# A change to a kernel

A Trainium2 kernel in Tile. Each change is traced through the code before it is run; then its result is given, and at the end why.

## The inputs

From the reference program:

~~~python
kernel_name = 'mk_decoder_preln_d1_seqx_r4_6cbac6'
~~~

The reference program's inputs, by name, type and shape:

~~~text
x: float32 [4, 512, 256]
ctx_1024: float32 [4, 1601, 256]
mask_BxSxS2_bk1: bool [4, 512, 1601]
L0_attn_W_in: float32 [1024, 256]
L0_attn_W_conv: float32 [512, 1, 4]
L0_attn_b_conv: float32 [512]
L0_attn_W_x: float32 [32, 512]
L0_attn_W_dt: float32 [512, 512]
L0_attn_b_dt: float32 [512]
L0_attn_W_out: float32 [256, 512]
L0_attn_A_log: float32 [512, 16]
L0_attn_D: float32 [512]
L0_xattn_Wq: float32 [256, 256]
L0_xattn_bq: float32 [256]
L0_xattn_Wk: float32 [256, 256]
L0_xattn_bk: float32 [256]
L0_xattn_Wv: float32 [256, 256]
L0_xattn_bv: float32 [256]
L0_xattn_Wo: float32 [256, 256]
L0_xattn_bo: float32 [256]
L0_ffn_Wg: float32 [8, 256]
L0_ffn_W1: float32 [8, 704, 256]
L0_ffn_W2: float32 [8, 704, 256]
L0_ffn_W3: float32 [8, 256, 704]
~~~

## The kernel

This version passes the check below.

~~~python
from contextlib import ExitStack
import concourse.bass as bass
import concourse.tile as tile
from concourse import mybir
from concourse.bass import IndirectOffsetOnAxis
F32 = mybir.dt.float32
FPR = mybir.dt.float32r
BF = mybir.dt.bfloat16
U8 = mybir.dt.uint8
I32 = mybir.dt.int32
U32 = mybir.dt.uint32
AF = mybir.ActivationFunctionType
ALU = mybir.AluOpType
AX = mybir.AxisListType
PSUM = bass.MemoryType.PSUM
DRAM = bass.MemoryType.DRAM
MULT, ADD, SUB, MAX, MIN = ALU.mult, ALU.add, ALU.subtract, ALU.max, ALU.min
NB, S, D, DI, NS = 4, 512, 256, 512, 16
CK, WIN = 1601, 512
NE, H = 8, 704
T = NB * S
CAP, NTL = 640, 5
XGR = 2048
ROW = D + 2
EPS = 1e-5
NEG = -1.0e9
C_BCONV, C_WCONV, C_ALOG, C_D, C_BDT, C_BQ, C_BK, C_BV, C_END = 0, 4, 20, 84, 88, 92, 94, 96, 98
def body(tc, x, ctx, mask, small, bo, winT, wdtT, wxB, woutT, wqT, wkT, wv, woT, wgT, w12, w3, out):
    nc = tc.nc
    V, G, A, P, SP = nc.vector, nc.gpsimd, nc.scalar, nc.tensor, nc.sync
    main = ExitStack()
    dp = main.enter_context(tc.tile_pool(name="dram", bufs=1, space=DRAM))
    x2d = dp.tile([T, D], F32, name="x2d")
    xg = dp.tile([NE * XGR, ROW], F32, name="xg")
    bd = dp.tile([NB, NS, S], F32, name="bd")
    const = main.enter_context(tc.tile_pool(name="const", bufs=1))
    def ct(shape, dt, name):
        return const.tile(shape, dt, tag=name, name=name)
    phF, phS = ExitStack(), ExitStack()
    sb = phF.enter_context(tc.tile_pool(name="sb", bufs=1, side="right"))
    ss = phS.enter_context(tc.tile_pool(name="ss", bufs=1, side="left"))
    psm = phF.enter_context(tc.tile_pool(name="psm", bufs=3, space=PSUM))
    pst = phF.enter_context(tc.tile_pool(name="pst", bufs=2, space=PSUM))
    psb = phS.enter_context(tc.tile_pool(name="psb", bufs=3, space=PSUM))
    def wt(shape, name, pool=ss):
        return pool.tile(shape, F32, tag=name, name=name)
    A.preload_act_table_set("natural_log_exp_and_others")
    xt, xf = {}, {}
    def load_x(b, to, name):
        to[b] = sb.tile([128, 4, D], F32, tag="xt", bufs=3, name=f"{name}{b}")
        SP.dma_start(to[b], x[b * S:(b + 1) * S, :].rearrange("(c p) d -> p c d", p=128))
    load_x(0, xt, "xa")
    sm = ct([128, C_END], F32, "sm")
    SP.dma_start(sm, small)
    w_in0 = ss.tile([128, 4, 2, 128], F32, tag="a", bufs=4, name="w_in0")
    SP.dma_start(w_in0, winT[0:4].rearrange("j p c m -> p j c m"))
    w_xB = wt([128, 4, 16], "w_xB")
    SP.dma_start(w_xB, wxB)
    w_dt0 = ss.tile([128, 4, 4, 128], F32, tag="a", bufs=4, name="w_dt0")
    SP.dma_start(w_dt0, wdtT.rearrange("j p c m -> p j c m"))
    w_out = wt([128, 4, D], "w_out", sb)
    w_q = ct([128, 2, D], F32, "w_q")
    w_k = ct([128, 2, D], F32, "w_k")
    w_g = ct([128, 2, NE], F32, "w_g")
    ident = ct([128, 128], F32, "ident")
    G.memset(ident, 1.0)
    G.affine_select(ident, ident, [[-1, 128]], ALU.is_equal, 0.0, base=0, channel_multiplier=1)
    half = ct([128, 4], F32, "half")
    G.memset(half, -0.5)
    negA = ct([128, 4, NS], F32, "negA")
    A.activation(negA.rearrange("p a b -> p (a b)"), sm[:, C_ALOG:C_ALOG + 64], AF.Exp)
    V.tensor_scalar(negA.rearrange("p a b -> p (a b)"), negA.rearrange("p a b -> p (a b)"), -1.0, None, MULT)
    flags = ct([128, 24], F32, "flags")
    G.memset(flags, 0.0)
    ones_bf = ct([128, 128], BF, "ones_bf")
    G.memset(ones_bf, 1.0)
    tri_bf = ct([128, 128], BF, "tri_bf")
    G.affine_select(tri_bf, ones_bf, [[1, 128]], ALU.is_gt, 0.0, base=0, channel_multiplier=-1)
    negi_bf = ct([128, 128], BF, "negi_bf")
    G.memset(negi_bf, NEG)
    G.affine_select(negi_bf, negi_bf, [[-1, 128]], ALU.is_equal, 0.0, base=0, channel_multiplier=1)
    iota8 = ct([128, 8], F32, "iota8")
    G.iota(iota8, [[1, 8]], base=0, channel_multiplier=0, allow_small_or_imprecise_dtypes=True)
    base8 = ct([128, 8], F32, "base8")
    G.iota(base8, [[XGR, 8]], base=0, channel_multiplier=0, allow_small_or_imprecise_dtypes=True)
    tokid = ct([128, 16], I32, "tokid")
    G.iota(tokid, [[128, 16]], base=0, channel_multiplier=1)
    kc1 = ct([128, 13], F32, "kc1")
    G.iota(kc1, [[-128, 13]], base=2048, channel_multiplier=-1, allow_small_or_imprecise_dtypes=True)
    kc2 = ct([128, 13], F32, "kc2")
    G.iota(kc2, [[128, 13]], base=1, channel_multiplier=1, allow_small_or_imprecise_dtypes=True)
    macc = ct([128, NE], BF, "macc")
    G.memset(macc, 0.0)
    wvo = ct([128, 2, D], F32, "wvo")
    bob = ct([128, D], F32, "bob")
    def cp(eng, o, i):
        if eng == "a":
            A.activation(o, i, AF.Identity)
        elif eng == "v":
            V.tensor_copy(o, i)
        else:
            G.tensor_copy(o, i)
    def mm_ps(name):
        return psm.tile([128, 512], F32, tag="mm", name=name)
    def tp_ps(name):
        return pst.tile([128, 512], F32, tag="tp", name=name)
    def prefill():
        fill = ss.tile([128, NTL, ROW], F32, tag="u", bufs=2, name="fill")
        G.memset(fill, 0.0)
        for j in range(NTL):
            G.iota(fill[:, j, D + 1:D + 2].bitcast(I32), [[0, 1]], base=T + j * 128, channel_multiplier=1)
        for e in range(NE):
            SP.dma_start(xg[e * XGR:e * XGR + CAP, :].rearrange("(j p) d -> p j d", p=128), fill)
        SP.dma_start(out[T:T + CAP, :].rearrange("(j p) d -> p j d", p=128), fill[:, :, 0:D])
    def prep_w():
        wvt = sb.tile([128, 2, D], F32, tag="fx", bufs=5, name="wvt")
        SP.dma_start(wvt, wv)
        wot = sb.tile([128, 2, D], F32, tag="fx", bufs=5, name="wot")
        SP.dma_start(wot, woT)
        bor = sb.tile([1, D], F32, tag="bor", name="bor")
        SP.dma_start(bor, bo)
        onesr = sb.tile([1, 128], F32, tag="onesr", name="onesr")
        G.memset(onesr, 1.0)
        ps = mm_ps("ps_wvo")
        for j in range(2):
            for c in range(2):
                P.matmul(ps[:, j * D:(j + 1) * D], wvt[:, c, j * 128:(j + 1) * 128], wot[:, c, :],
                         start=c == 0, stop=c == 1)
        cp("v", wvo.rearrange("p a b -> p (a b)"), ps)
        bvb = sb.tile([128, 2, 128], F32, tag="p", bufs=2, name="bvb")
        for c in range(2):
            V.tensor_copy(bvb[:, c, :], sm[:, C_BV + c:C_BV + c + 1].to_broadcast([128, 128]))
        ps = mm_ps("ps_bo")
        for c in range(2):
            P.matmul(ps[:, 0:D], bvb[:, c, :], wot[:, c, :], start=c == 0, stop=False)
        P.matmul(ps[:, 0:D], onesr, bor, start=False, stop=True)
        cp("v", bob, ps[:, 0:D])
    def rstd_of(var, n):
        t = sb.tile([128, n], F32, tag=f"rs{n}", bufs=3, name="rs")
        V.tensor_scalar(t, var, EPS, None, ADD)
        r = sb.tile([128, n], F32, tag=f"rr{n}", bufs=3, name="rr")
        G.tensor_tensor(r, t, half[:, 0:n], ALU.pow)
        return r
    def stats(mv, src):
        st = sb.tile([128, 6], F32, tag="st", bufs=3, name="st")
        V.bn_stats(st, src)
        V.bn_aggr(mv, st)
    st8 = {}
    ZHOLD = True
    def a_steps(b, part="A"):
        d = st8.setdefault(b, {})
        xn = {}
        def s_ln():
            mv = sb.tile([128, 4, 2], F32, tag="mv2", bufs=2, name=f"mv1{b}")
            for tt in range(4):
                stats(mv[:, tt, :], xt[b][:, tt, :])
            r = rstd_of(mv[:, :, 1], 4)
            for tt in range(4):
                xn[tt] = sb.tile([128, D], F32, tag="xn", bufs=4, name=f"xn{b}_{tt}")
                V.tensor_scalar(xn[tt], xt[b][:, tt, :], mv[:, tt, 0:1], r[:, tt:tt + 1], SUB, MULT)
        def s_tp():
            d["xnT"] = sb.tile([128, 2, S], F32, tag="fx", bufs=5, name=f"xnT{b}")
            for c in range(2):
                ps = tp_ps(f"ps_xnT{b}{c}")
                for tt in range(4):
                    P.transpose(ps[:, tt * 128:(tt + 1) * 128], xn[tt][:, c * 128:(c + 1) * 128], ident)
                cp("a" if c else "v", d["xnT"][:, c, :], ps)
        def s_in(j):
            def f():
                if j == 0:
                    d["xs"] = ss.tile([128, 4, S], F32, tag="xs", bufs=1, name=f"xs{b}")
                if j == 4:
                    d["sr"] = ss.tile([128, 4, S], F32, tag="sr", bufs=1, name=f"sr{b}")
                if b == 0 and j < 4:
                    w_in = w_in0[:, j]
                else:
                    w_in = ss.tile([128, 2, 128], F32, tag="w_in", bufs=3, name=f"w_in{b}{j}")
                    SP.dma_start(w_in, winT[j])
                ps = mm_ps(f"ps_in{b}{j}")
                for c in range(2):
                    P.matmul(ps, w_in[:, c, :], d["xnT"][:, c, :], start=c == 0, stop=c == 1)
                if j >= 4:
                    cp("a", d["sr"][:, j - 4, :], ps)
                else:
                    o = d["xs"][:, j, :]
                    w = C_WCONV + 4 * j
                    A.activation(o, ps, AF.Identity, bias=sm[:, C_BCONV + j:C_BCONV + j + 1], scale=sm[:, w + 3:w + 4])
                    for s in range(1, 4):
                        V.scalar_tensor_tensor(o[:, s:], ps[:, 0:S - s], sm[:, w + 3 - s:w + 4 - s], o[:, s:], MULT, ADD)
            return f
        def s_silu():
            for t in ([d["xs"]] if b < NB else []) + ([st8[b - 1]["sr"]] if b else []):
                f = t.rearrange("p a b -> p (a b)")
                A.activation(f, f, AF.Silu)
            tc.keep_in_program_order(A.preload_act_table_set("natural_log_exp_and_others"))
        def s_B():
            ps = mm_ps(f"ps_B{b}")
            for k in range(4):
                P.matmul(ps[0:NS, :], w_xB[:, k, :], d["xs"][:, k, :], start=k == 0, stop=k == 3)
            bT = ss.tile([NS, S], F32, tag="bT", bufs=1, name=f"bT{b}")
            cp("v", bT, ps[0:NS, :])
            SP.dma_start(bd[b], bT)
            d["B"] = ss.tile([128, 4, NS], F32, tag="B", bufs=2, name=f"B{b}")
            ps = tp_ps(f"ps_Bt{b}")
            for tt in range(4):
                P.transpose(ps[:, tt * NS:(tt + 1) * NS], bT[:, tt * 128:(tt + 1) * 128], ident[0:NS, 0:NS])
            cp("v", d["B"].rearrange("p a b -> p (a b)"), ps[:, 0:64])
        def s_dt(h):
            def f():
                if h == 0:
                    d["dt"] = ss.tile([128, 4, S], F32, tag="dt", bufs=2, name=f"dt{b}")
                    d["u"] = ss.tile([128, 4, S], F32, tag="u", bufs=2, name=f"u{b}")
                for i in range(2):
                    j = 2 * h + i
                    if b == 0:
                        w_dt = w_dt0[:, j]
                    else:
                        w_dt = ss.tile([128, 4, 128], F32, tag="w_dt", bufs=2, name=f"w_dt{b}{j}")
                        SP.dma_start(w_dt, wdtT[j])
                    ps = mm_ps(f"ps_dt{b}{j}")
                    for k in range(4):
                        P.matmul(ps, w_dt[:, k, :], d["xs"][:, k, :], start=k == 0, stop=k == 3)
                    bj = sm[:, C_BDT + j:C_BDT + j + 1]
                    V.tensor_scalar(d["dt"][:, j, :], ps, bj, 40.0, ADD, MIN)
                    if ZHOLD:
                        d[f"psz{j}"] = ps
                    else:
                        A.activation(d["u"][:, j, :], ps, AF.Identity, bias=bj)
            return f
        def s_sp(h):
            def f():
                z = d["u"][:, 2 * h:2 * h + 2, :].rearrange("p a b -> p (a b)")
                t = d["dt"][:, 2 * h:2 * h + 2, :].rearrange("p a b -> p (a b)")
                xs = d["xs"][:, 2 * h:2 * h + 2, :].rearrange("p a b -> p (a b)")
                A.activation(t, t, AF.Exp)
                A.activation(t, t, AF.Ln, bias=1.0)
                if ZHOLD:
                    for j in (2 * h, 2 * h + 1):
                        o = d["dt"][:, j, :]
                        V.scalar_tensor_tensor(o, d[f"psz{j}"], sm[:, C_BDT + j:C_BDT + j + 1], o, ADD, MAX)
                else:
                    V.tensor_tensor(t, t, z, MAX)
                V.tensor_tensor(z, t, xs, MULT)
            return f
        def s_uT(h):
            def f():
                if h == 0:
                    d["uT"] = ss.tile([128, 4, DI], F32, tag="uT", bufs=1, name=f"uT{b}")
                for q in range(2):
                    ps = tp_ps(f"ps_uT{b}{h}{q}")
                    for i in range(2):
                        for j in range(2):
                            tt = 2 * q + i
                            P.transpose(ps[:, (2 * i + j) * 128:(2 * i + j + 1) * 128], d["u"][:, 2 * h + j, tt * 128:(tt + 1) * 128], ident)
                    cp("a" if q else "v", d["uT"][:, 2 * q:2 * q + 2, h * 256:(h + 1) * 256], ps.rearrange("p (a b) -> p a b", a=2))
            return f
        if part == "R":
            return [s_in(j) for j in range(4, 8)]
        if b == NB:
            return [s_silu]
        return [s_ln, s_tp] + [s_in(j) for j in range(4)] + [s_silu, s_B] + [
            s_dt(0), s_sp(0), s_dt(1), s_sp(1), s_uT(0), s_uT(1)]
    PATHS = ["BABBABBABBBBBBBB"] * 3 + ["BABABABABABABABA"]
    BENG = "a"
    cnt = [0]
    S1N = 5
    ACC = "dddddddddddddddd"
    def s_n(b, n):
        d = st8[b]
        if n == S1N:
            a = d["S1"] = ss.tile([128, 4, S], F32, tag="S1", bufs=1, name=f"S1{b}")
        else:
            a = ss.tile([128, 4, S], F32, tag="a", bufs=4, name=f"a{b}_{n}")
        if PATHS[b][n] == "A":
            for j in range(4):
                A.activation(a[:, j, :], d["dt"][:, j, :], AF.Exp, scale=negA[:, j, n:n + 1])
            bt = []
            for tt in range(4):
                t = ss.tile([128, DI], F32, tag="bt", bufs=4, name=f"bt{b}_{n}_{tt}")
                eng = BENG[cnt[0] % len(BENG)]
                cnt[0] += 1
                sc = d["B"][:, tt, n:n + 1]
                if eng == "a":
                    A.activation(t, d["uT"][:, tt, :], AF.Copy, scale=sc)
                elif eng == "g":
                    G.tensor_scalar(t, d["uT"][:, tt, :], sc, 1.0, MULT, MULT)
                else:
                    V.tensor_scalar(t, d["uT"][:, tt, :], sc, None, MULT)
                bt.append(t)
            for j in range(4):
                ps = psb.tile([128, 512], F32, tag="b", name=f"ps_b{b}_{n}_{j}")
                for tt in range(4):
                    P.transpose(ps[:, tt * 128:(tt + 1) * 128], bt[tt][:, j * 128:(j + 1) * 128], ident)
                V.tensor_tensor_scan(a[:, j, :], a[:, j, :], ps, 0.0, MULT, ADD)
        else:
            bb = ss.tile([128, S], F32, tag="bb", bufs=2, name=f"bb{b}_{n}")
            SP.dma_start(bb, bd[b, n:n + 1, :].partition_broadcast(128))
            G.tensor_tensor(a, d["u"], bb.unsqueeze(1).to_broadcast([128, 4, S]), MULT)
            for j in range(4):
                ps = psb.tile([128, 512], F32, tag="b", name=f"ps_b{b}_{n}_{j}")
                A.activation(ps, d["dt"][:, j, :], AF.Exp, scale=negA[:, j, n:n + 1])
                V.tensor_tensor_scan(a[:, j, :], ps, a[:, j, :], 0.0, MULT, ADD)
        if n == 0:
            d["S"] = ss.tile([128, 4, S], F32, tag="S", bufs=2, name=f"S{b}")
            for j in range(4):
                V.scalar_tensor_tensor(d["S"][:, j, :], d["xs"][:, j, :], sm[:, C_D + j:C_D + j + 1], a[:, j, :], MULT, ADD)
        else:
            def flat(t):
                return t.rearrange("p a b -> p (a b)")
            def acc(eng, o, i):
                if eng == "d":
                    G.dma_start(o, i, accum_op=ADD)
                else:
                    {"g": G, "v": V}[eng].tensor_tensor(o, o, i, ADD)
            if n != S1N:
                acc(ACC[n], flat(d["S1" if n % 2 and n > S1N else "S"]), flat(a))
            if n == NS - 1 and b < NB - 1:
                acc("d", flat(d["S"]), flat(d["S1"]))
    k0 = []
    def windows():
        cs = sb.tile([128, NB, 13], F32, tag="cs", name="cs")
        for b in range(NB):
            mk = ss.tile([128, 4, CK + 3], U8, tag="a", bufs=4, name=f"mk{b}")
            G.memset(mk[:, :, CK:], 1)
            SP.dma_start(mk[:, :, 0:CK], mask[b * S:(b + 1) * S, :].rearrange("(c p) k -> p c k", p=128))
            mi = mk.bitcast(I32)
            for i, j in ((0, 1), (2, 3), (0, 2)):
                V.tensor_tensor(mi[:, i, :], mi[:, i, :], mi[:, j, :], ALU.bitwise_and)
            mb = ss.tile([128, 13 * 128], BF, tag="a", bufs=4, name=f"mb{b}")
            G.memset(mb[:, CK:], 1.0)
            A.activation(mb[:, 0:CK], mk[:, 0, 0:CK], AF.Copy)
            ps = tp_ps(f"ps_cnt{b}")
            for kc in range(13):
                P.matmul(ps[:, kc:kc + 1], mb[:, kc * 128:(kc + 1) * 128], ones_bf[:, 0:1], start=True, stop=True)
            V.tensor_copy(cs[:, b, :], ps[:, 0:13])
        t = sb.tile([128, 2, NB, 13], F32, tag="kt", name="kt")
        for i, kc in enumerate((kc1, kc2)):
            V.scalar_tensor_tensor(t[:, i, :, :], cs, 127.5, kc.unsqueeze(1).to_broadcast([128, NB, 13]), ALU.is_lt, MULT)
        m = sb.tile([128, 2 * NB], F32, tag="km", name="km")
        V.tensor_reduce(m, t.rearrange("p a b c -> p (a b) c"), AX.X, MAX)
        r = sb.tile([1, 4, NB], F32, tag="kr", name="kr")
        for h in range(2):
            ps = tp_ps(f"ps_k{h}")
            for i in range(NB):
                P.transpose(ps[0:1, i * 128:(i + 1) * 128], m[:, h * NB + i:h * NB + i + 1], ident)
            V.tensor_reduce(r[:, h, :], ps[0:1, :].rearrange("p (a b) -> p a b", a=NB), AX.X, MAX)
        V.tensor_scalar(r[:, 2, :], r[:, 0, :], -1.0, 2048.0, MULT, ADD)
        V.tensor_scalar(r[:, 2, :], r[:, 2, :], float(CK - WIN), None, MIN)
        V.tensor_tensor(r[:, 3, :], r[:, 1, :], r[:, 2, :], SUB)
        V.tensor_scalar(flags[0:1, 0:NB], r[:, 3, :], WIN + 0.5, None, ALU.is_gt)
        ki = sb.tile([1, NB], I32, tag="ki", name="ki")
        V.tensor_copy(ki, r[:, 2, :])
        for b in range(NB):
            k0.append(nc.values_load(ki[0:1, b:b + 1], min_val=0, max_val=CK - WIN,
                                     engines=[mybir.EngineType.SP, mybir.EngineType.Pool]))
    def k_steps(b):
        L = []
        d = st8.setdefault(b, {})
        def s_win():
            d["cx"] = sb.tile([128, 4, D], F32, tag="fx", bufs=5, name=f"cx{b}")
            SP.dma_start(d["cx"], ctx[b, bass.ds(k0[b], WIN), :].rearrange("(c p) d -> p c d", p=128))
            d["mw"] = sb.tile([128, 4, WIN], BF, tag="mw", name=f"mw{b}")
            G.dma_start(d["mw"], mask[b * S:(b + 1) * S, bass.ds(k0[b], WIN)].rearrange("(c p) k -> p c k", p=128))
        def s_cT():
            d["cxT"] = sb.tile([128, 2, WIN], F32, tag="fx", bufs=5, name=f"cxT{b}")
            for c in range(2):
                ps = tp_ps(f"ps_cxT{b}{c}")
                for kc in range(4):
                    P.transpose(ps[:, kc * 128:(kc + 1) * 128], d["cx"][:, kc, c * 128:(c + 1) * 128], ident)
                cp("a" if c else "v", d["cxT"][:, c, :], ps)
        def s_K(j):
            def f():
                if j == 0:
                    d["KT"] = sb.tile([128, 2, WIN], F32, tag="KT", name=f"KT{b}")
                ps = mm_ps(f"ps_K{b}{j}")
                for c in range(2):
                    P.matmul(ps, w_k[:, c, j * 128:(j + 1) * 128], d["cxT"][:, c, :], start=c == 0, stop=c == 1)
                A.activation(d["KT"][:, j, :], ps, AF.Identity, bias=sm[:, C_BK + j:C_BK + j + 1])
            return f
        def s_V(h):
            def f():
                if h == 0:
                    d["VT"] = sb.tile([128, 4, D], F32, tag="VT", name=f"VT{b}")
                ps = mm_ps(f"ps_V{b}{h}")
                for i in range(2):
                    kc = 2 * h + i
                    for c in range(2):
                        P.matmul(ps[:, i * D:(i + 1) * D], d["cxT"][:, c, kc * 128:(kc + 1) * 128], wvo[:, c, :],
                                 start=c == 0, stop=c == 1)
                V.tensor_tensor(d["VT"][:, 2 * h:2 * h + 2, :], ps.rearrange("p (a b) -> p a b", a=2),
                                bob.unsqueeze(1).to_broadcast([128, 2, D]), ADD)
            return f
        L += [s_win, s_cT] + [s_K(0), s_K(1), s_V(0), s_V(1)]
        return L
    def f_steps(b):
        L = []
        d = st8[b]
        def s_y(j):
            def f():
                if b == NB - 1:
                    V.tensor_tensor(d["S"][:, j, :], d["S"][:, j, :], d["S1"][:, j, :], ADD)
                V.tensor_tensor(d["S"][:, j, :], d["S"][:, j, :], d["sr"][:, j, :], MULT)
            return f
        def s_out(tt):
            def f():
                if tt == 0:
                    d["mv2"] = sb.tile([128, 4, 2], F32, tag="mv2", bufs=2, name=f"mv2{b}")
                ps = mm_ps(f"ps_out{b}{tt}")
                for j in range(4):
                    P.matmul(ps[:, 0:D], d["S"][:, j, tt * 128:(tt + 1) * 128], w_out[:, j, :], start=j == 0, stop=j == 3)
                x2 = xf[b][:, tt, :]
                V.tensor_tensor(x2, ps[:, 0:D], x2, ADD)
                r0 = b * S + tt * 128
                SP.dma_start(x2d[r0:r0 + 128, :], x2)
                stats(d["mv2"][:, tt, :], x2)
            return f
        def s_ln2():
            r = rstd_of(d["mv2"][:, :, 1], 4)
            for tt in range(4):
                d[f"x2n{tt}"] = sb.tile([128, D], F32, tag="xn", bufs=4, name=f"x2n{b}{tt}")
                V.tensor_scalar(d[f"x2n{tt}"], xf[b][:, tt, :], d["mv2"][:, tt, 0:1], r[:, tt:tt + 1], SUB, MULT)
        def s_tp():
            d["x2T"] = sb.tile([128, 2, S], F32, tag="fx", bufs=5, name=f"x2T{b}")
            for c in range(2):
                ps = tp_ps(f"ps_x2T{b}{c}")
                for tt in range(4):
                    P.transpose(ps[:, tt * 128:(tt + 1) * 128], d[f"x2n{tt}"][:, c * 128:(c + 1) * 128], ident)
                cp("a" if c else "v", d["x2T"][:, c, :], ps)
        def s_Q(j):
            def f():
                if j == 0:
                    d["QT"] = sb.tile([128, 2, S], F32, tag="fx", bufs=5, name=f"QT{b}")
                ps = mm_ps(f"ps_Q{b}{j}")
                for c in range(2):
                    P.matmul(ps, w_q[:, c, j * 128:(j + 1) * 128], d["x2T"][:, c, :], start=c == 0, stop=c == 1)
                A.activation(d["QT"][:, j, :], ps, AF.Identity, bias=sm[:, C_BQ + j:C_BQ + j + 1])
            return f
        def s_sc(qt):
            def f():
                ps = mm_ps(f"ps_s{b}{qt}")
                for c in range(2):
                    P.matmul(ps, d["QT"][:, c, qt * 128:(qt + 1) * 128], d["KT"][:, c, :], start=c == 0, stop=False)
                P.matmul(ps, negi_bf, d["mw"][:, qt, :], start=False, stop=True)
                nm = d[f"nm{qt}"] = sb.tile([128, 3], F32, tag="nm", bufs=4, name=f"nm{b}{qt}")
                V.tensor_reduce(nm[:, 0:1], ps, AX.X, MAX, negate=True)
                V.tensor_scalar(flags[:, 4 + 4 * b + qt:5 + 4 * b + qt], nm[:, 0:1], 5e8, None, ALU.is_gt)
                p = d[f"p{qt}"] = sb.tile([128, WIN], F32, tag="p", bufs=2, name=f"p{b}{qt}")
                A.activation(p, ps, AF.Exp, bias=nm[:, 0:1], accum_out=nm[:, 1:2])
                V.reciprocal(nm[:, 2:3], nm[:, 1:2])
            return f
        def s_av(qt):
            def f():
                p, nm = d[f"p{qt}"], d[f"nm{qt}"]
                pp = tp_ps(f"ps_p{b}{qt}")
                for kc in range(4):
                    P.transpose(pp[:, kc * 128:(kc + 1) * 128], p[:, kc * 128:(kc + 1) * 128], ident)
                pT = sb.tile([128, WIN], F32, tag="pT", bufs=2, name=f"pT{b}{qt}")
                cp("a", pT, pp)
                po = mm_ps(f"ps_o{b}{qt}")
                for kc in range(4):
                    P.matmul(po[:, 0:D], pT[:, kc * 128:(kc + 1) * 128], d["VT"][:, kc, :], start=kc == 0, stop=kc == 3)
                x3 = sb.tile([128, D], F32, tag="x3", bufs=2, name=f"x3{b}{qt}")
                V.scalar_tensor_tensor(x3, po[:, 0:D], nm[:, 2:3], xf[b][:, qt, :], MULT, ADD)
                r0 = b * S + qt * 128
                SP.dma_start(out[r0:r0 + 128, :], x3)
                d[f"x3{qt}"] = x3
                if qt % 2 == 0:
                    d["mv3"] = sb.tile([128, 2, 2], F32, tag="mv3", bufs=2, name=f"mv3{b}{qt}")
                stats(d["mv3"][:, qt % 2, :], x3)
            return f
        def s_rows(g):
            def f():
                r = rstd_of(d["mv3"][:, :, 1], 2)
                rows = sb.tile([128, 2, 2, ROW], F32, tag="rows", bufs=2, name=f"rows{b}{g}")
                d["rows"] = rows
                pg = tp_ps(f"ps_g{b}{g}")
                for i in range(2):
                    qt = 2 * g + i
                    V.tensor_scalar(rows[:, i, :, 0:D], d[f"x3{qt}"].unsqueeze(1).to_broadcast([128, 2, D]),
                                    d["mv3"][:, i, 0:1], r[:, i:i + 1], SUB, MULT)
                    pt = tp_ps(f"ps_x3T{b}{qt}")
                    for c in range(2):
                        P.transpose(pt[:, c * 128:(c + 1) * 128], rows[:, i, 0, c * 128:(c + 1) * 128], ident)
                    xT = sb.tile([128, 2, 128], F32, tag="xT", bufs=2, name=f"xT{b}{qt}")
                    cp("a", xT.rearrange("p a b -> p (a b)"), pt[:, 0:256])
                    for c in range(2):
                        P.matmul(pg[:, i * NE:(i + 1) * NE], xT[:, c, :], w_g[:, c, :], start=c == 0, stop=c == 1)
                sc = sb.tile([128, 2, NE], F32, tag="sc", bufs=2, name=f"sc{b}{g}")
                V.tensor_copy(sc.rearrange("p a b -> p (a b)"), pg[:, 0:2 * NE])
                d["sc"] = sc
            return f
        def s_route(g):
            def f():
                sc, rows = d["sc"], d["rows"]
                mx = sb.tile([128, 2, 8], F32, tag="mx", bufs=2, name=f"mx{b}{g}")
                ix = sb.tile([128, 2, 8], U32, tag="ix", bufs=2, name=f"ix{b}{g}")
                for i in range(2):
                    V.max(mx[:, i, :], sc[:, i, :])
                    V.max_index(ix[:, i, :], mx[:, i, :], sc[:, i, :])
                ixf = sb.tile([128, 2, 2], F32, tag="ixf", bufs=2, name=f"ixf{b}{g}")
                V.tensor_copy(ixf, ix[:, :, 0:2])
                oh = sb.tile([128, 4, NE], F32, tag="oh", bufs=2, name=f"oh{b}{g}")
                V.tensor_tensor(oh, iota8.unsqueeze(1).to_broadcast([128, 4, NE]),
                                ixf.rearrange("p a b -> p (a b)").unsqueeze(2).to_broadcast([128, 4, NE]), ALU.is_equal)
                oh4 = oh.rearrange("p (a b) e -> p a b e", a=2)
                m = sb.tile([128, 2, NE], BF, tag="m", bufs=2, name=f"m{b}{g}")
                V.tensor_tensor(m, oh4[:, :, 0, :], oh4[:, :, 1, :], ADD)
                pr = tp_ps(f"ps_r{b}{g}")
                for i in range(2):
                    o = pr[:, i * NE:(i + 1) * NE]
                    P.matmul(o, tri_bf, m[:, i, :], start=True, stop=False)
                    P.matmul(o, ones_bf, macc, start=False, stop=i == 0)
                    if i:
                        P.matmul(o, ones_bf, m[:, 0, :], start=False, stop=True)
                for i in range(2):
                    V.tensor_tensor(macc, macc, m[:, i, :], ADD)
                rk = sb.tile([128, 2, NE], F32, tag="rk", bufs=2, name=f"rk{b}{g}")
                V.tensor_tensor(rk, pr[:, 0:2 * NE].rearrange("p (a e) -> p a e", a=2),
                                base8.unsqueeze(1).to_broadcast([128, 2, NE]), ADD)
                V.tensor_tensor(oh4, oh4, rk.unsqueeze(2).to_broadcast([128, 2, 2, NE]), MULT)
                sl = sb.tile([128, 4], F32, tag="sl", bufs=2, name=f"sl{b}{g}")
                V.tensor_reduce(sl, oh, AX.X, ADD)
                si = sb.tile([128, 4], U32, tag="si", bufs=2, name=f"si{b}{g}")
                V.tensor_copy(si, sl)
                t0 = 4 * b + 2 * g
                V.tensor_copy(rows[:, :, :, D], mx[:, :, 0:2])
                V.tensor_copy(rows[:, :, :, D + 1].bitcast(I32), tokid[:, t0:t0 + 2].unsqueeze(2).to_broadcast([128, 2, 2]))
                for i in range(2):
                    for k in range(2):
                        n = 2 * i + k
                        ins = G.indirect_dma_start(xg[:, :], IndirectOffsetOnAxis(ap=si[:, n:n + 1], axis=0), rows[:, i, k, :], None)
                        tc.declare_no_dep(ins.ins, group="xg", reason="the rows differ")
                        tc.add_to_no_dep_group("xg", ins.ins)
            return f
        L += [s_y(j) for j in range(4)] + [s_out(t) for t in range(4)] + [s_ln2, s_tp, s_Q(0), s_Q(1)]
        L += [s_sc(0), s_sc(1), s_av(0), s_sc(2), s_av(1), s_rows(0), s_sc(3), s_route(0), s_av(2), s_av(3), s_rows(1), s_route(1)]
        return L
    for f in a_steps(0):
        f()
    windows()
    load_x(1, xt, "xa")
    prep_w()
    for t, a in ((w_k, wkT), (w_q, wqT), (w_out, woutT), (w_g, wgT)):
        SP.dma_start(t, a)
    TURNS = {"R": (0.0, 3.0), "F": (4.0, 13.0), "A": (1.0, 9.0), "k": (9.0, 10.0), "K": (13.0, 15.0)}
    TURNS3 = {"R": (0.0, 3.0), "F": (0.0, 9.0), "A": (3.0, 4.0), "k": (6.0, 7.0), "K": (9.0, 12.0)}
    for b in range(NB):
        if b > 0:
            load_x(b - 1, xf, "xf")
        if b == 0:
            prefill()
        elif b + 1 < NB:
            load_x(b + 1, xt, "xa")
        tn = TURNS if b + 1 < NB else TURNS3
        lists = []
        if b > 0:
            F = f_steps(b - 1)
            for f in F[0:4]:
                f()
            lists.append((F[4:], *tn["F"]))
        lists.append((a_steps(b, "R"), *tn["R"]))
        lists.append((a_steps(b + 1), *tn["A"]))
        K = k_steps(b)
        lists += [(K[0:1], *tn["k"]), (K[1:], *tn["K"])]
        side = sorted(((t0 + (t1 - t0) * i / len(L), k, i, f) for k, (L, t0, t1) in enumerate(lists) for i, f in enumerate(L)),
                      key=lambda v: v[:3])
        for n in range(NS):
            s_n(b, n)
            while side and side[0][0] <= n:
                side.pop(0)[3]()
        for v in side:
            v[3]()
    load_x(NB - 1, xf, "xf")
    F = f_steps(NB - 1)
    for f in F[0:8]:
        f()
    phS.close()
    mo = ExitStack()
    mw = mo.enter_context(tc.tile_pool(name="mw", bufs=1, side="left"))
    for f in F[8:]:
        f()
    ps = tp_ps("ps_tot")
    P.matmul(ps[:, 0:NE], ones_bf, macc, start=True, stop=True)
    tot = sb.tile([128, NE], F32, tag="tot", name="tot")
    V.tensor_scalar(tot, ps[:, 0:NE], CAP + 0.5, None, ALU.is_gt)
    V.tensor_reduce(flags[:, 20:21], tot, AX.X, MAX)
    fm = sb.tile([128, 1], F32, tag="fm", name="fm")
    V.tensor_reduce(fm, flags, AX.X, MAX)
    ps = tp_ps("ps_fl")
    P.transpose(ps[0:1, 0:128], fm, ident)
    bad_f = ct([1, 1], F32, "bad_f")
    V.tensor_reduce(bad_f, ps[0:1, 0:128], AX.X, MAX)
    bad_i = ct([1, 1], I32, "bad_i")
    V.tensor_copy(bad_i, bad_f)
    HT = CAP // 2
    def split(hi, lo, src):
        A.activation(hi, src, AF.Copy)
        V.tensor_tensor(lo, src, hi.bitcast(F32), SUB)
    def load_w(e):
        wa = mw.tile([128, 2, 2 * H], F32, tag="wa", bufs=2, name=f"wa{e}")
        for c in range(2):
            SP.dma_start(wa[:, c, :], w12[e, :, c, :])
        wb = mw.tile([128, 6, D], F32, tag="wb", bufs=2, name=f"wb{e}")
        SP.dma_start(wb, w3[e])
        return wa, wb
    def load_x_rows(e):
        xr = mx_.tile([128, NTL, ROW], F32, tag="xr", bufs=2, name=f"xr{e}")
        SP.dma_start(xr, xg[e * XGR:e * XGR + CAP, :].rearrange("(j p) d -> p j d", p=128))
        return xr
    ld, lx, pr = {}, {}, {}
    def prep_steps(e):
        d = pr[e] = {}
        def s_wa(c, h):
            def f():
                if c == 0 and h == 0:
                    d["wah"] = mw.tile([128, 2, 2 * H], FPR, tag="wah", bufs=2, name=f"wah{e}")
                    d["wal"] = mw.tile([128, 2, 2 * H], FPR, tag="wal", bufs=2, name=f"wal{e}")
                cs = slice(h * 768, min(2 * H, h * 768 + 768))
                split(d["wah"][:, c, cs], d["wal"][:, c, cs], ld[e][0][:, c, cs])
            return f
        def s_wb(h):
            def f():
                if h == 0:
                    d["wbh"] = mw.tile([128, 6, D], FPR, tag="wbh", bufs=2, name=f"wbh{e}")
                    d["wbl"] = mw.tile([128, 6, D], FPR, tag="wbl", bufs=2, name=f"wbl{e}")
                hs = slice(h * 3, h * 3 + 3)
                split(d["wbh"][:, hs, :], d["wbl"][:, hs, :], ld[e][1][:, hs, :])
            return f
        def s_x(j):
            def f():
                if j == 0:
                    d["xh"] = mx_.tile([128, 2, CAP], FPR, tag="xh", bufs=2, name=f"xh{e}")
                    d["xl"] = mx_.tile([128, 2, CAP], FPR, tag="xl", bufs=2, name=f"xl{e}")
                xr = lx[e]
                ps = py.tile([128, 512], F32, tag="y", name=f"ps_xe{e}{j}")
                for c in range(2):
                    P.transpose(ps[:, c * 128:(c + 1) * 128], xr[:, j, c * 128:(c + 1) * 128], ident)
                pv = ps[:, 0:256].rearrange("p (a b) -> p a b", a=2)
                cs = slice(j * 128, (j + 1) * 128)
                A.activation(d["xh"][:, :, cs], pv, AF.Copy)
                V.tensor_tensor(d["xl"][:, :, cs], pv, d["xh"][:, :, cs].bitcast(F32), SUB)
            return f
        W = [s_wa(0, 0), s_wa(1, 0), s_wa(0, 1), s_wa(1, 1), s_wb(0), s_wb(1)]
        X = [s_x(j) for j in range(NTL)]
        return W, X
    def three(ps, d, cols):
        k = 0
        for c in range(2):
            for w, xx in (("wah", "xh"), ("wah", "xl"), ("wal", "xh")):
                for h in range(2):
                    P.matmul(ps[:, h, 0:HT], d[w][:, c, cols], d[xx][:, c, h * HT:(h + 1) * HT], start=k == 0, stop=k == 5)
                k += 1
    def v2(ap):
        return ap.rearrange("p (a b) -> p a b", a=2)
    def expert_steps(e):
        L = []
        d = pr[e]
        def s_h(hc):
            def f():
                if hc == 0:
                    d["gh"] = mx_.tile([128, 6, CAP], FPR, tag="gh", bufs=1, name=f"gh{e}")
                    d["gl"] = mx_.tile([128, 6, CAP], FPR, tag="gl", bufs=1, name=f"gl{e}")
                gh, gl = d["gh"], d["gl"]
                pg_ = pg.tile([128, 2, 512], F32, tag="g", name=f"ps_g{e}{hc}")
                three(pg_, d, slice(hc * 256, hc * 256 + 128))
                sg = mx_.tile([128, CAP], F32, tag="sg", bufs=2, name=f"sg{e}{hc}")
                g = mx_.tile([128, CAP], F32, tag="gg", bufs=2, name=f"gg{e}{hc}")
                if hc < 5:
                    pu = pg.tile([128, 2, 512], F32, tag="g", name=f"ps_u{e}{hc}")
                    three(pu, d, slice(hc * 256 + 128, hc * 256 + 256))
                    A.activation(v2(sg), pg_[:, :, 0:HT], AF.Silu)
                    V.tensor_tensor(v2(g), pu[:, :, 0:HT], v2(sg), MULT)
                    A.activation(gh[:, hc, :], g, AF.Copy)
                    V.tensor_tensor(gl[:, hc, :], g, gh[:, hc, :].bitcast(F32), SUB)
                else:
                    A.activation(v2(sg)[0:64], pg_[0:64, :, 0:HT], AF.Silu)
                    V.tensor_tensor(v2(g)[0:64], pg_[64:128, :, 0:HT], v2(sg)[0:64], MULT)
                    A.activation(gh[0:64, hc, :], g[0:64, :], AF.Copy)
                    V.tensor_tensor(gh[64:128, hc, :], g[0:64, :], gh[0:64, hc, :].bitcast(F32), SUB)
            return f
        def s_y(j):
            def f():
                gh, gl, wbh, wbl, xr = d["gh"], d["gl"], d["wbh"], d["wbl"], lx[e]
                ps = py.tile([128, 512], F32, tag="y", name=f"ps_y{e}{j}")
                cs = slice(j * 128, (j + 1) * 128)
                k = 0
                for hc in range(5):
                    for gg, ww in ((gh, wbh), (gh, wbl), (gl, wbh)):
                        P.matmul(ps[:, 0:D], gg[:, hc, cs], ww[:, hc, :], start=k == 0, stop=False)
                        k += 1
                P.matmul(ps[:, 0:D], gh[:, 5, cs], wbh[:, 5, :], start=False, stop=False)
                P.matmul(ps[:, 0:D], gh[0:64, 5, cs], wbl[0:64, 5, :], start=False, stop=True)
                y = mx_.tile([128, D], F32, tag="y", bufs=6, name=f"y{e}{j}")
                V.tensor_scalar(y, ps[:, 0:D], xr[:, j, D:D + 1], None, MULT)
                i = G.indirect_dma_start(out[:, :], IndirectOffsetOnAxis(ap=xr[:, j, D + 1:D + 2].bitcast(U32), axis=0), y, None,
                                         compute_op=ADD, bounds_check=T + CAP - 1, oob_is_err=True)
                tc.declare_no_dep(i.ins, group=f"y{e}", reason="the rows of one expert differ")
                tc.add_to_no_dep_group(f"y{e}", i.ins)
            return f
        return [s_h(h) for h in range(6)] + [s_y(j) for j in range(NTL)]
    steps = {}
    for e in range(2):
        ld[e] = load_w(e)
        steps[e] = prep_steps(e)
        for f in steps[e][0]:
            f()
    phF.close()
    mx_ = mo.enter_context(tc.tile_pool(name="mx", bufs=1, side="left"))
    pg = mo.enter_context(tc.tile_pool(name="pg", bufs=3, space=PSUM))
    py = mo.enter_context(tc.tile_pool(name="py", bufs=2, space=PSUM))
    lx[0], lx[1] = load_x_rows(0), load_x_rows(1)
    for f in steps[0][1]:
        f()
    for e in range(NE):
        L = expert_steps(e)
        M = list(steps[e + 1][1]) if e + 1 < NE else []
        if e + 2 < NE:
            steps[e + 2] = prep_steps(e + 2)
            M2 = steps[e + 2][0]
            ld[e + 2] = load_w(e + 2)
        else:
            M2 = []
        q = sorted([(k / len(M), 0, k, f) for k, f in enumerate(M)] + [(0.3 + k / len(M2), 1, k, f) for k, f in enumerate(M2)],
                   key=lambda v: v[:3])
        for k, f in enumerate(L):
            f()
            while q and q[0][0] <= (k + 1) / len(L):
                q.pop(0)[3]()
        for v in q:
            v[3]()
        if e + 2 < NE:
            lx[e + 2] = load_x_rows(e + 2)
    mo.close()
    def general():
        with tc.tile_pool(name="gk", bufs=1) as gk, tc.tile_pool(name="gs", bufs=2) as gs, \
                tc.tile_pool(name="gpm", bufs=4, space=PSUM) as gpm, tc.tile_pool(name="gpt", bufs=2, space=PSUM) as gpt:
            KC = 13
            def norm(dst, src):
                st = gs.tile([128, 6], F32, tag="st", name="st")
                V.bn_stats(st, src)
                mv = gs.tile([128, 2], F32, tag="mv", name="mv")
                V.bn_aggr(mv, st)
                t = gs.tile([128, 2], F32, tag="t", name="t")
                V.tensor_scalar(t[:, 0:1], mv[:, 1:2], EPS, None, ADD)
                G.tensor_tensor(t[:, 1:2], t[:, 0:1], half[:, 0:1], ALU.pow)
                V.tensor_scalar(dst, src, mv[:, 0:1], t[:, 1:2], SUB, MULT)
            def turn(dst, src, n):
                ps = gpt.tile([128, 512], F32, tag="tp", name="tp")
                for c in range(n):
                    P.transpose(ps[:, c * 128:(c + 1) * 128], src[:, c * 128:(c + 1) * 128], ident)
                A.activation(dst, ps[:, 0:n * 128], AF.Copy)
            for b in range(NB):
                cx = gk.tile([128, KC, D], F32, tag="cx", name="cx")
                G.memset(cx[:, 12, :], 0.0)
                SP.dma_start(cx[:, 0:12, :], ctx[b, 0:1536, :].rearrange("(c p) d -> p c d", p=128))
                SP.dma_start(cx[0:CK - 1536, 12, :], ctx[b, 1536:CK, :])
                cxT = gk.tile([128, 2, KC * 128], F32, tag="cxT", name="cxT")
                for kc in range(KC):
                    ps = gpt.tile([128, 512], F32, tag="tp", name="tp")
                    for c in range(2):
                        P.transpose(ps[:, c * 128:(c + 1) * 128], cx[:, kc, c * 128:(c + 1) * 128], ident)
                    A.activation(cxT[:, :, kc * 128:(kc + 1) * 128], ps[:, 0:256].rearrange("p (a b) -> p a b", a=2), AF.Copy)
                KT = gk.tile([128, 2, KC * 128], F32, tag="KT", name="KT")
                VT = gk.tile([128, KC, D], F32, tag="VT", name="VT")
                for j in range(2):
                    for k in range(0, KC * 128, 416):
                        ps = gpm.tile([128, 512], F32, tag="mm", name="mm")
                        for c in range(2):
                            P.matmul(ps[:, 0:416], w_k[:, c, j * 128:(j + 1) * 128], cxT[:, c, k:k + 416], start=c == 0, stop=c == 1)
                        A.activation(KT[:, j, k:k + 416], ps[:, 0:416], AF.Identity, bias=sm[:, C_BK + j:C_BK + j + 1])
                for kc in range(KC):
                    ps = gpm.tile([128, 512], F32, tag="mm", name="mm")
                    for c in range(2):
                        P.matmul(ps[:, 0:D], cxT[:, c, kc * 128:(kc + 1) * 128], wvo[:, c, :], start=c == 0, stop=c == 1)
                    V.tensor_tensor(VT[:, kc, :], ps[:, 0:D], bob, ADD)
                with tc.For_i(0, S, 128) as i:
                    x2 = gs.tile([128, D], F32, tag="x2", name="x2")
                    SP.dma_start(x2, x2d[bass.ds(i + b * S, 128), :])
                    mk = gs.tile([128, CK], U8, tag="mk", name="mk")
                    SP.dma_start(mk, mask[bass.ds(i + b * S, 128), :])
                    xn = gs.tile([128, D], F32, tag="xn", name="xn")
                    norm(xn, x2)
                    xT = gs.tile([128, 2, 128], F32, tag="xT", name="xT")
                    turn(xT.rearrange("p a b -> p (a b)"), xn, 2)
                    QT = gs.tile([128, 2, 128], F32, tag="QT", name="QT")
                    for j in range(2):
                        ps = gpm.tile([128, 512], F32, tag="mm", name="mm")
                        for c in range(2):
                            P.matmul(ps[:, 0:128], w_q[:, c, j * 128:(j + 1) * 128], xT[:, c, :], start=c == 0, stop=c == 1)
                        A.activation(QT[:, j, :], ps[:, 0:128], AF.Identity, bias=sm[:, C_BQ + j:C_BQ + j + 1])
                    nmk = gk.tile([128, CK], F32, tag="nmk", name="nmk")
                    V.tensor_scalar(nmk, mk, -1.0, 1.0, MULT, ADD)
                    s = gk.tile([128, KC * 128], F32, tag="s", name="s")
                    for k in range(0, CK, 512):
                        w = min(512, CK - k)
                        ps = gpm.tile([128, 512], F32, tag="mm", name="mm")
                        for c in range(2):
                            P.matmul(ps[:, 0:w], QT[:, c, :], KT[:, c, k:k + w], start=c == 0, stop=c == 1)
                        V.tensor_tensor(s[:, k:k + w], ps[:, 0:w], nmk[:, k:k + w], MULT)
                        V.scalar_tensor_tensor(s[:, k:k + w], mk[:, k:k + w], NEG, s[:, k:k + w], MULT, ADD)
                    nm = gs.tile([128, 3], F32, tag="nm", name="nm")
                    V.tensor_reduce(nm[:, 0:1], s[:, 0:CK], AX.X, MAX, negate=True)
                    A.activation(s[:, 0:CK], s[:, 0:CK], AF.Exp, bias=nm[:, 0:1], accum_out=nm[:, 1:2])
                    G.memset(s[:, CK:], 0.0)
                    V.reciprocal(nm[:, 2:3], nm[:, 1:2])
                    pT = gk.tile([128, KC, 128], F32, tag="pT", name="pT")
                    for k in range(0, KC, 4):
                        w = min(4, KC - k)
                        turn(pT[:, k:k + w, :].rearrange("p a b -> p (a b)"), s[:, k * 128:(k + w) * 128], w)
                    po = gpm.tile([128, 512], F32, tag="mm", name="po")
                    for kc in range(KC):
                        P.matmul(po[:, 0:D], pT[:, kc, :], VT[:, kc, :], start=kc == 0, stop=kc == KC - 1)
                    acc = gs.tile([128, D], F32, tag="acc", name="acc")
                    V.scalar_tensor_tensor(acc, po[:, 0:D], nm[:, 2:3], x2, MULT, ADD)
                    x3n = gs.tile([128, D], F32, tag="xn", name="x3n")
                    norm(x3n, acc)
                    x3T = gs.tile([128, 2, 128], F32, tag="xT", name="x3T")
                    turn(x3T.rearrange("p a b -> p (a b)"), x3n, 2)
                    ps = gpm.tile([128, 512], F32, tag="mm", name="mm")
                    for c in range(2):
                        P.matmul(ps[:, 0:NE], x3T[:, c, :], w_g[:, c, :], start=c == 0, stop=c == 1)
                    sc = gs.tile([128, NE], F32, tag="sc", name="sc")
                    V.tensor_copy(sc, ps[:, 0:NE])
                    mx = gs.tile([128, 8], F32, tag="mx", name="mx")
                    V.max(mx, sc)
                    ix = gs.tile([128, 8], U32, tag="ix", name="ix")
                    V.max_index(ix, mx, sc)
                    ixf = gs.tile([128, 2], F32, tag="ixf", name="ixf")
                    V.tensor_copy(ixf, ix[:, 0:2])
                    wd = gs.tile([128, NE], F32, tag="wd", name="wd")
                    w1 = gs.tile([128, NE], F32, tag="w1", name="w1")
                    V.tensor_scalar(wd, iota8, ixf[:, 0:1], mx[:, 0:1], ALU.is_equal, MULT)
                    V.tensor_scalar(w1, iota8, ixf[:, 1:2], mx[:, 1:2], ALU.is_equal, MULT)
                    V.tensor_tensor(wd, wd, w1, ADD)
                    for e in range(NE):
                        wa = gs.tile([128, 2, 2 * H], F32, tag="wa", name="wa")
                        SP.dma_start(wa, w12[e])
                        wb = gs.tile([128, 6, D], F32, tag="wb", name="wb")
                        SP.dma_start(wb, w3[e])
                        py = gpt.tile([128, 512], F32, tag="y", bufs=1, name="py")
                        for hc in range(6):
                            n = 128 if hc < 5 else 64
                            pp = gpm.tile([128, 512], F32, tag="mm", name="pp")
                            for c in range(2):
                                P.matmul(pp[:, 0:128], wa[:, c, hc * 256:hc * 256 + 128], x3T[:, c, :], start=c == 0, stop=c == 1)
                            if hc < 5:
                                pu = gpm.tile([128, 512], F32, tag="mm", name="pu")
                                for c in range(2):
                                    P.matmul(pu[:, 0:128], wa[:, c, hc * 256 + 128:hc * 256 + 256], x3T[:, c, :], start=c == 0, stop=c == 1)
                                up = pu[:, 0:128]
                            else:
                                up = pp[64:128, 0:128]
                            g = gs.tile([128, 128], F32, tag="g", name="g")
                            A.activation(g[0:n, :], pp[0:n, 0:128], AF.Silu)
                            V.tensor_tensor(g[0:n, :], up, g[0:n, :], MULT)
                            P.matmul(py[:, 0:D], g[0:n, :], wb[0:n, hc, :], start=hc == 0, stop=hc == 5)
                        V.scalar_tensor_tensor(acc, py[:, 0:D], wd[:, e:e + 1], acc, MULT, ADD)
                    SP.dma_start(out[bass.ds(i + b * S, 128), :], acc)
    bad = nc.values_load(bad_i[0:1, 0:1], min_val=0, max_val=1)
    with tc.If(bad != 0):
        general()
    main.close()
def layout(i):
    import numpy as np
    def pm(a, n):
        return np.ascontiguousarray(a.reshape(n, 128, -1).transpose(1, 0, 2))
    def col(v):
        return v.reshape(-1, 128).T
    small = np.concatenate([
        col(i["L0_attn_b_conv"]),
        i["L0_attn_W_conv"].reshape(4, 128, 4).transpose(1, 0, 2).reshape(128, 16),
        i["L0_attn_A_log"].reshape(4, 128, 16).transpose(1, 0, 2).reshape(128, 64),
        col(i["L0_attn_D"]), col(i["L0_attn_b_dt"]), col(i["L0_xattn_bq"]), col(i["L0_xattn_bk"]), col(i["L0_xattn_bv"]),
    ], axis=1)
    w1, w2 = i["L0_ffn_W1"].transpose(0, 2, 1), i["L0_ffn_W2"].transpose(0, 2, 1)
    both = np.concatenate([np.concatenate([w1[:, :, h:h + 128], w2[:, :, h:h + 128]], axis=2) for h in range(0, H, 128)], axis=2)
    w12 = np.ascontiguousarray(both.reshape(8, 2, 128, 2 * H).transpose(0, 2, 1, 3))
    w3 = i["L0_ffn_W3"].transpose(0, 2, 1)
    w3 = np.concatenate([w3, w3[:, 640:704]], axis=1).reshape(8, 6, 128, D).transpose(0, 2, 1, 3)
    return {
        "x": np.ascontiguousarray(i["x"].reshape(T, D)),
        "ctx": np.ascontiguousarray(i["ctx_1024"]),
        "mask": np.ascontiguousarray(i["mask_BxSxS2_bk1"].reshape(T, CK)),
        "small": np.ascontiguousarray(small),
        "bo": i["L0_xattn_bo"].reshape(1, D),
        "winT": np.ascontiguousarray(i["L0_attn_W_in"].reshape(8, 128, 2, 128).transpose(0, 3, 2, 1)),
        "wdtT": np.ascontiguousarray(i["L0_attn_W_dt"].reshape(4, 128, 4, 128).transpose(0, 3, 2, 1)),
        "wxB": pm(i["L0_attn_W_x"][16:32].T, 4), "woutT": pm(i["L0_attn_W_out"].T, 4),
        "wqT": pm(i["L0_xattn_Wq"].T, 2), "wkT": pm(i["L0_xattn_Wk"].T, 2),
        "wv": pm(i["L0_xattn_Wv"], 2), "woT": pm(i["L0_xattn_Wo"].T, 2), "wgT": pm(i["L0_ffn_Wg"].T, 2),
        "w12": w12, "w3": np.ascontiguousarray(w3),
    }
def kernel(**inputs):
    import numpy as np
    import concourse.bacc as bacc
    from concourse.bass_utils import run_bass_kernel_spmd
    nc = bacc.Bacc("TRN2", target_bir_lowering=False, num_devices=1, dynamic_dma_scratch_size=4096)
    arrays = layout({k: np.asarray(v) for k, v in inputs.items()})
    args = {n: nc.dram_tensor(n, a.shape, mybir.dt.from_np(a.dtype), kind="ExternalInput").ap() for n, a in arrays.items()}
    out = nc.dram_tensor("out", (T + CAP, D), F32, kind="ExternalOutput").ap()
    with tile.TileContext(nc, schedule_with_timeline_sim=True) as tc:
        body(tc, out=out, **args)
    r = run_bass_kernel_spmd(nc, [arrays], core_ids=[0])
    return r.results[0]["out"][:T].reshape(NB, S, D)
~~~

## The check

Each version is built for the chip and then run in the instruction-level simulator with its race detector on. The run must end, and the outputs must be finite and agree with the reference within bounds. A version can fail by a data race, a semaphore race, a deadlock, NaN or inf, wrong values, a read of memory that it has not written, or a refusal by the build. The simulator fills memory that was never written with NaN and refuses most reads of bytes that still belong to an earlier tile. Tile gives a tile its slot at its first write; tiles of one tag take their slots in the order in which the code first writes them, while other ready work may be reordered; a deadlock over slots is found when the kernel is built.

## Change 1, to the kernel above

~~~diff
--- before.py
+++ after.py
@@ -542,8 +542,8 @@
     prep_w()
     for t, a in ((w_k, wkT), (w_q, wqT), (w_out, woutT), (w_g, wgT)):
         SP.dma_start(t, a)
-    TURNS = {"R": (0.0, 3.0), "F": (4.0, 13.0), "A": (1.0, 9.0), "k": (9.0, 10.0), "K": (13.0, 15.0)}
-    TURNS3 = {"R": (0.0, 3.0), "F": (0.0, 9.0), "A": (3.0, 4.0), "k": (6.0, 7.0), "K": (9.0, 12.0)}
+    TURNS = {"R": (0.0, 4.5), "F": (0.0, 11.0), "A": (0.5, 10.0), "k": (-1.0, 0.0), "K": (0.0, 4.0)}
+    TURNS3 = {"R": (0.0, 7.0), "F": (0.0, 9.0), "A": (7.0, 8.0), "k": (-1.0, 0.0), "K": (0.0, 4.0), "k3": (9.0, 10.0), "K3": (10.0, 14.0)}
     for b in range(NB):
         if b > 0:
             load_x(b - 1, xf, "xf")
@@ -560,8 +560,12 @@
             lists.append((F[4:], *tn["F"]))
         lists.append((a_steps(b, "R"), *tn["R"]))
         lists.append((a_steps(b + 1), *tn["A"]))
-        K = k_steps(b)
-        lists += [(K[0:1], *tn["k"]), (K[1:], *tn["K"])]
+        if b > 0:
+            K = k_steps(b - 1)
+            lists += [(K[0:1], *tn["k"]), (K[1:], *tn["K"])]
+        if b == NB - 1:
+            K = k_steps(b)
+            lists += [(K[0:1], *tn["k3"]), (K[1:], *tn["K3"])]
         side = sorted(((t0 + (t1 - t0) * i / len(L), k, i, f) for k, (L, t0, t1) in enumerate(lists) for i, f in enumerate(L)),
                       key=lambda v: v[:3])
         for n in range(NS):
~~~

### Trace

1. The diff, hunk by hunk.
- Hunk 1 changes `TURNS` and `TURNS3` and adds keys `k3`, `K3`. Only emission order moves. Tags touched include `fx` (5 slots), `mm` (3 banks), `tp` (2 banks), `xn` (4), `mv2` (2), `p` (2), and `xs`, `sr`, `uT`, `KT`, `VT`, `mw` (1 each).
- Hunk 2 runs `k_steps(b - 1)` on trip b>0, no K steps on trip 0, and also `k_steps(3)` on trip 3.

2. Turn times. `side` is sorted, so emission follows them.
- Trips 1, 2, F (20 steps, 0.55i): out 0, .55, 1.1, 1.65; ln2 2.2; tp 2.75; Q 3.3, 3.85; sc0 4.4; sc1 4.95; av0 5.5; sc2 6.05; av1 6.6; rows0 7.15; sc3 7.7; av2 8.8; av3 9.35.
- R: 0, 1.125, 2.25, 3.375.
- A (14 steps, .5+.679i): ln .5; tp 1.18; in 1.86 to 3.89; silu 4.57; B 5.25; dt0 5.93; sp0 6.61; dt1 7.29; sp1 7.96; uT 8.64, 9.32.
- K: win -1; cT 0; K .8, 1.6; V 2.4, 3.2.
- Trip 3, F (0.45i): tp 2.25; Q 2.7, 3.15; sc0 3.6; av0 4.5; sc3 6.3; av3 7.65. R: 0, 1.75, 3.5, 5.25. silu 7. k3 9. K3 10 to 13.2.

3. Are `KT`, `VT`, `mw` of batch b-1 written before F reads them? `s_sc` reads `d["KT"]` and `d["mw"]` at 4.4 (3.6 on trip 3), after writes at -1, .8 and 1.6. `s_av` reads `d["VT"]` at 5.5 (4.5), after 2.4 and 3.2. Both lists use `st8[b-1]`. Batches 0, 1, 2 are made on trips 1, 2, 3, and batch 3 by `k3`/`K3`, before `f_steps(NB - 1)`. `k0` is filled by `windows()` before the loop.

4. Single slots of those three tags. On trip 2, `KT1` at .8 follows the last reader of `KT0`, sc3 of trip 1. On trip 3, `mw3` at 9 and `KT3` at 10.8 follow sc3 at 6.3, and `VT3` at 12.4 follows av3 at 7.65. Every previous holder's readers are emitted first.

5. Does `s_silu` meet an unwritten quarter? It rewrites `d["xs"]` and `st8[b - 1]["sr"]` whole. Trips 0 to 2: `sr` is finished at 3.375, `xs` at 3.89, silu comes at 4.57. Trip 3: last R step 5.25, silu 7. The new `sr` at turn 0 follows `F[0:4]` (`s_y`), the last readers of the old one.

6. `xs` and `uT`. `xs(b+1)` is written at 1.86; the last reader of `xs(b)` is the `n == 0` branch of `s_n`. `uT(b+1)` at 8.64 is emitted after `s_n(b, 9)`. In `"BABBABBABBBBBBBB"` the A paths are n=1, 4, 7, so `uT(b)` is last read at n=7. `uT3` is written on trip 2 and never replaced.

7. Does `fx` exceed 5 slots? Trip 1: `xnT1` lives to 3.375, `cx0` from -1 to 0, `cxT0` from 0 to 3.2, `xnT2` from 1.18, `x2T0` from 2.75 to 3.85, `QT0` from 3.3 to 7.7. At 2.75 four are live: `xnT1`, `cxT0`, `xnT2`, `x2T0`. At 3.3 `cxT0` is done and `QT0` keeps the count at four. Trip 2 repeats this. Trip 3 at 2.7 holds `xnT3`, `cxT2`, `x2T2`, `QT2`, four again; `cx3` and `cxT3` arrive after 9 with all of these done.

8. `mm` with `ZHOLD`: `s_dt` keeps `psz0`, `psz1` until `s_sp`, leaving one bank. Can the steps between dt0 (5.93) and sp0 (6.61) run on it?
- sc2 takes the bank. Its last reader, `A.activation(p, ps, AF.Exp, ...)`, needs a `p` slot: `p0` was released by av0 at 5.5 and `p1` holds the other. The bank frees without `s_sp`.
- av1's `po` takes it next. Its reader writes `x3`, where only `x3_0` is live out of 2.
- Between dt1 (7.29) and sp1 (7.96) lies sc3 alone. `p1` was freed by av1, so `p3` gets a slot.
No cycle forms. `s_sp` first writes `u(b+1)` into the slot that `u(b-1)`, or `fill` on trip 0, has left.

9. `xn`, `mv2`, `xt`, `tp`. `xn` is written at .5 and read at 1.18, before `x2n` takes the four slots at 2.2. `mv2(b-1)` (0 to 2.2) and `mv1(b+1)` (.5) overlap, two tiles in `bufs=2`. `xt` holds `xf(b-1)` and `xa(b+1)`, two of three. Each `tp` tile is read within the step that writes it, so interleaving adds no held bank.

10. No instruction, operand, shape or tag is new, so space and engine legality stay as they were. The F list keeps its internal order, so `macc` and the ranks accumulate batch by batch. `bd[b+1]` is written at 5.25, a full trip before its reads. Semaphores come from Tile's dependency tracking, and the `declare_no_dep` groups are untouched.

11. Weighing. No read precedes its writer and no tag runs out. The riskiest spots are the third `mm` bank between dt0 and sp0, closed by av0 freeing `p0` before `A.activation(p, ps, AF.Exp, ...)` of sc2, and `VT2` finishing at 3.2, ahead of av0 at 4.5 on trip 3. The version should pass.

Verdict before the run: it passes the check (chance of passing: 90 in 100).

### Result

The version passed the check.

## Why change 1 passed

A near version read memory that it had not written, or went out of bounds:

~~~text
RuntimeError: Attempt to read data for sbuf tensor sr0_499 (id: 71) accessed memory that's partially uninitialized
~~~

From that version to this one:

~~~diff
--- before.py
+++ after.py
@@ -543,5 +543,5 @@
     for t, a in ((w_k, wkT), (w_q, wqT), (w_out, woutT), (w_g, wgT)):
         SP.dma_start(t, a)
-    TURNS = {"R": (0.0, 8.0), "F": (0.0, 11.0), "A": (0.5, 10.0), "k": (-1.0, 0.0), "K": (0.0, 4.0)}
+    TURNS = {"R": (0.0, 4.5), "F": (0.0, 11.0), "A": (0.5, 10.0), "k": (-1.0, 0.0), "K": (0.0, 4.0)}
     TURNS3 = {"R": (0.0, 7.0), "F": (0.0, 9.0), "A": (7.0, 8.0), "k": (-1.0, 0.0), "K": (0.0, 4.0), "k3": (9.0, 10.0), "K3": (10.0, 14.0)}
     for b in range(NB):
~~~

The place where the two versions part is `s_silu`, which reads and rewrites the previous batch's gate tile whole: `[st8[b - 1]["sr"]] if b else []`, then `A.activation(f, f, AF.Silu)`. That tile is filled one quarter per R step by `cp("a", d["sr"][:, j - 4, :], ps)`.

The deciding rule comes from the code. Steps are emitted in order of `t0 + (t1 - t0) * i / len(L)`, so no R step may have a turn above silu's. Silu has index `i` = 6, counted from 0, among the 14 steps in `"A": (0.5, 10.0)`, turn 0.5 + 9.5·6/14 = 4.57.

With `"R": (0.0, 4.5)` the quarters fall at 0, 1.125, 2.25 and 3.375, all earlier. On trip 3, `"R": (0.0, 7.0)` ends at 5.25, ahead of silu at 7.0.

The near version's `"R": (0.0, 8.0)` gives 0, 2, 4, 6. On trip 0 silu reads `sr0` with three quarters written and `[:, 3, :]` still missing. That matches the message: `sr0_499`, "partially uninitialized". In the original kernel the same lines were safe because R ended at 2.25 and silu came at 4.43.

On a chip the near version would likely leave that quarter without its Silu (not run).

The trace in hindsight. The forecast was right. Step 5 decided it: `sr` finished at 3.375 and silu at 4.57, the ordering that the near version breaks.

Step 10 is false in "a full trip before its reads". `bd[b+1]` is written at turn 5.25, after `s_n(b, 6)`, and first read in `s_n(b + 1, 0)`, with nine `s_n` calls (n=7 to 15) between. The write still comes first.

Step 11 named the `mm` bank and `VT2` as riskiest and left out `sr`, where the near version failed. The pass settles the slot counts of steps 4, 7, 8 and 9 for the build.

To carry over. When turn ranges of interleaved step lists are changed, compute the turn of the last partial write to each tile filled in pieces and compare it with the turn of the first step, in any list, that reads the tile whole.
